# A change to a kernel

A Trainium2 kernel in Tile for eight cores. Each change is traced through the code before it is run; then its result is given, and at the end why.

## The inputs

From the reference program:

~~~python
kernel_name = 'mk_sandwich_d1_jaxref_r4_0ccf14'
_drawn_inputs = setup_float32
def setup_float32(seed: int=0):
    np.random.seed(seed)
    _w = jnp.asarray
    def _L0_attn_setup():
        import jax, jax.numpy as jnp
        import numpy as np
        HIDDEN = 256
        NUM_HEAD = 16
        HEAD_DIM = HIDDEN // NUM_HEAD
        B, S = (2, 512)
        key = jax.random.key(0)
        ks = jax.random.split(key, 9)
        std = 1.0 / np.sqrt(HIDDEN)
        x = jax.random.normal(ks[0], (B, S, HIDDEN), dtype=jnp.float32)
        Wq = jax.random.normal(ks[1], (HIDDEN, HIDDEN), dtype=jnp.float32) * std
        Wk = jax.random.normal(ks[2], (HIDDEN, HIDDEN), dtype=jnp.float32) * std
        Wv = jax.random.normal(ks[3], (HIDDEN, HIDDEN), dtype=jnp.float32) * std
        Wo = jax.random.normal(ks[4], (HIDDEN, HIDDEN), dtype=jnp.float32) * std
        bq = jax.random.normal(ks[5], (HIDDEN,), dtype=jnp.float32) * std
        bk = jax.random.normal(ks[6], (HIDDEN,), dtype=jnp.float32) * std
        bv = jax.random.normal(ks[7], (HIDDEN,), dtype=jnp.float32) * std
        bo = jax.random.normal(ks[8], (HIDDEN,), dtype=jnp.float32) * std
        return {'x': x, 'Wq': Wq, 'bq': bq, 'Wk': Wk, 'bk': bk, 'Wv': Wv, 'bv': bv, 'Wo': Wo, 'bo': bo}
    _L0_attn_in = _L0_attn_setup()
    def _L0_ffn_setup():
        import jax, jax.numpy as jnp
        import numpy as np
        HIDDEN = 256
        INTER = 1024
        key = jax.random.key(0)
        k1, k2, k3, k4, k5 = jax.random.split(key, 5)
        hidden_states = jax.random.normal(k1, (4, 512, HIDDEN), dtype=jnp.float32)
        W1 = jax.random.normal(k2, (HIDDEN, INTER), dtype=jnp.float32) * (1.0 / np.sqrt(HIDDEN))
        b1 = jax.random.normal(k3, (INTER,), dtype=jnp.float32) * 0.02
        W2 = jax.random.normal(k4, (INTER, HIDDEN), dtype=jnp.float32) * (1.0 / np.sqrt(INTER))
        b2 = jax.random.normal(k5, (HIDDEN,), dtype=jnp.float32) * 0.02
        return {'hidden_states': hidden_states, 'W1': W1, 'b1': b1, 'W2': W2, 'b2': b2}
    _L0_ffn_in = _L0_ffn_setup()
    _d = {'L0_attn_x': _L0_attn_in['x'], 'L0_attn_Wq': _L0_attn_in['Wq'], 'L0_attn_bq': _L0_attn_in['bq'], 'L0_attn_Wk': _L0_attn_in['Wk'], 'L0_attn_bk': _L0_attn_in['bk'], 'L0_attn_Wv': _L0_attn_in['Wv'], 'L0_attn_bv': _L0_attn_in['bv'], 'L0_attn_Wo': _L0_attn_in['Wo'], 'L0_attn_bo': _L0_attn_in['bo'], 'L0_ffn_W1': _L0_ffn_in['W1'], 'L0_ffn_b1': _L0_ffn_in['b1'], 'L0_ffn_W2': _L0_ffn_in['W2'], 'L0_ffn_b2': _L0_ffn_in['b2']}
    _x0 = _d['L0_attn_x']
    _d['L0_attn_x'] = jax.random.normal(jax.random.fold_in(jax.random.key(0), 1), (1, 4096, 256), dtype=_x0.dtype)
    del _x0
    return _d
def setup_float32(seed=0):
    import zlib
    import numpy as np
    out = dict(_drawn_inputs(seed))
    spreads = {}
    factors = {'L0_attn_bk': 8.0, 'L0_ffn_b1': 4.787, 'L0_ffn_b2': 3.454}
    for name, (base, spread) in spreads.items():
        noise = np.random.default_rng([zlib.crc32(name.encode()), seed]).standard_normal(out[name].shape)
        drawn = base * np.exp(spread * noise) if base else spread * noise
        out[name] = jnp.asarray(drawn.astype(out[name].dtype))
    for name, factor in factors.items():
        out[name] = (out[name] * factor).astype(out[name].dtype)
    return out
def setup_inputs():
    return {k: jnp.asarray(v).astype(jnp.bfloat16) for k, v in setup_float32(0).items()}
~~~

## The kernel

This version passes the check below.

~~~python
import numpy as np
import concourse.bass as bass
import concourse.tile as tile
from concourse import mybir
BF = mybir.dt.bfloat16
F32 = mybir.dt.float32
ALU = mybir.AluOpType
ACTF = mybir.ActivationFunctionType
NCH = 4
ORDER = [3, 0, 1, 2]
EPS = 1e-5
GROUPS = [list(range(8))]
def input_shard_spec():
    return {}
def _consts():
    import ml_dtypes
    ident = np.eye(128, dtype=np.float32).astype(ml_dtypes.bfloat16)
    p = np.arange(128)
    par = np.stack([(p // 16) % 2 == 0, (p // 16) % 2 == 1], 1).astype(np.float32).astype(ml_dtypes.bfloat16)
    di = np.arange(16)
    mask = np.stack([(8 * di[None, :] + r >= p[:, None]) for r in range(8)], 0)
    mask = mask.transpose(1, 0, 2).astype(np.float32).astype(ml_dtypes.bfloat16)
    return ident, par, mask
DIAG = [
    [(0, 0), (1, 0)],
    [(0, 1), (1, 1), (0, 6)],
    [(0, 2), (1, 2), (0, 4)],
    [(0, 3), (1, 3), (0, 5), (1, 5)],
]
DIAG_HALF = [(1, 4), (1, 6), (0, 7), (1, 7)]
def make_sets(c):
    banks = []
    full = [[(0, t, 0, 128), (1, t, 0, 128)] for t in range(8 * c)]
    diag = [[(b, 8 * c + e, 16 * e, 128 - 16 * e) for b, e in row] for row in [DIAG_HALF] + DIAG]
    for us in (full + diag[1:] + diag[:1] if c == ORDER[0] else diag + full):
        for j in range(4):
            banks.append((j, us, sum(2 * u[3] for u in us)))
    sets, cur = [], []
    for bk_ in banks:
        if len(cur) == 3 or (cur and cur[0][2] != bk_[2]):
            sets.append(cur)
            cur = []
        cur.append(bk_)
    sets.append(cur)
    return sets
def kernel(tc, ins, outs):
    nc = tc.nc
    x = ins["L0_attn_x"]
    out = outs[0]
    ident_np, par_np, mask_np = _consts()
    ident_d = nc.inline_tensor(ident_np, name="c_ident")
    par_d = nc.inline_tensor(par_np, name="c_par")
    mask_d = nc.inline_tensor(mask_np, name="c_mask")
    from contextlib import ExitStack
    with ExitStack() as st:
        cp = st.enter_context(tc.sbuf_pool(name="cp", bufs=1))
        wp = st.enter_context(tc.sbuf_pool(name="wp", bufs=2))
        pp = st.enter_context(tc.sbuf_pool(name="pp", bufs=10))
        ps = st.enter_context(tc.psum_pool(name="ps", bufs=1))
        st.enter_context(tc.manual_schedule())
        xf = x[0]
        xk_v = xf.rearrange("(g i p) d -> g p i d", i=4, p=128)
        xo_v = xf.rearrange("(g r p) d -> g p r d", r=8, p=128)
        xq_v = xf.rearrange("(c p r) d -> c p r d", p=128, r=8)
        xk = [cp.tile([128, 4, 256], BF, name=f"xk{g}") for g in range(2)]
        xo = cp.tile([128, 3, 256], BF, name="xo")
        xq = cp.tile([128, NCH, 256], BF, name="xq")
        ident = cp.tile([128, 128], BF, name="ident")
        wk = cp.tile([128, 2, 256], BF, name="wk")
        wq = cp.tile([128, 2, 256], BF, name="wq")
        wv = cp.tile([128, 2, 256], BF, name="wv")
        bk = cp.tile([128, 2], BF, name="bk")
        par = cp.tile([128, 2], BF, name="par")
        brow = cp.tile([128, 512], BF, name="brow")
        ones0 = cp.tile([128, 512], BF, name="ones0")
        bvB = cp.tile([128, 256], BF, name="bvB")
        mask = cp.tile([128, 16], BF, name="mask")
        epsT = cp.tile([128, 1], F32, name="epsT")
        neghalf = cp.tile([128, 8], F32, name="neghalf")
        scr = cp.tile([128, 2], F32, name="scr")
        c0 = ORDER[0]
        pidA = nc.scalar.partition_id()
        nc.sync.dma_start(out=xk[0][:, 0:1, :], in_=xk_v[0, :, 0:1, :])
        nc.sync.dma_start(out=xk[0][:, 1:4, :], in_=xk_v[0, :, 1:4, :])
        nc.scalar.dma_start(out=xq[:, c0, :].unsqueeze(1), in_=xq_v[c0, :, bass.ds(pidA, 1), :])
        nc.sync.dma_start(out=ident[:], in_=ident_d[:])
        nc.scalar.dma_start(out=xo[:, 0, :].unsqueeze(1), in_=xo_v[1, :, bass.ds(pidA, 1), :])
        nc.sync.dma_start(out=wk[:], in_=ins["L0_attn_Wk"].rearrange("(k p) n -> p k n", p=128))
        nc.sync.dma_start(out=wq[:], in_=ins["L0_attn_Wq"].rearrange("(k p) n -> p k n", p=128))
        nc.vector.memset(epsT[:], EPS)
        nc.vector.memset(brow[:], 0.0)
        nc.vector.memset(ones0[:], 0.0)
        nc.vector.memset(ones0[0:1, :], 1.0)
        nc.sync.dma_start(out=brow[0:1, 0:256], in_=ins["L0_attn_bk"][:].unsqueeze(0))
        nc.sync.dma_start(out=brow[0:1, 256:512], in_=ins["L0_attn_bq"][:].unsqueeze(0))
        nc.sync.dma_start(out=par[:], in_=par_d[:])
        nc.sync.dma_start(out=bk[:], in_=ins["L0_attn_bk"].rearrange("(b p) -> p b", p=128))
        nc.sync.dma_start(out=wv[:], in_=ins["L0_attn_Wv"].rearrange("(k p) n -> p k n", p=128))
        nc.sync.dma_start(out=bvB[:], in_=ins["L0_attn_bv"][:].partition_broadcast(128))
        nc.sync.dma_start(out=xk[1][:], in_=xk_v[1])
        pid = nc.sync.partition_id()
        for G in (1, 2):
            nc.sync.dma_start(out=xo[:, G, :].unsqueeze(1), in_=xo_v[G + 1, :, bass.ds(pid, 1), :])
        for c in ORDER[1:]:
            nc.sync.dma_start(out=xq[:, c, :].unsqueeze(1), in_=xq_v[c, :, bass.ds(pid, 1), :])
        nc.sync.dma_start(out=mask[:].unsqueeze(1), in_=mask_d[:, bass.ds(pid, 1), :])
        V = [cp.tile([128, 4, 16, 32], BF, name=f"V{g}") for g in range(2)]
        KT = [cp.tile([128, 2, 512], BF, name=f"KT{g}") for g in range(2)]
        KVo = [cp.tile([128, 768], BF, name=f"KVo{G}") for G in range(3)]
        KVg = [cp.tile([128, 8, 768], BF, name=f"KVg{G}") for G in range(3)]
        Y = [cp.tile([128, 256], BF, name=f"Y{c}") for c in range(NCH)]
        every = [cp.tile([128, 8, 256], BF, name=f"E{c}") for c in range(NCH)]
        OnT = [cp.tile([128, 16, 32], BF, name=f"OnT{i}") for i in range(2)]
        Qz = {c: cp.tile([128, 2, 2, 128], BF, name=f"Qz{c}") for c in range(NCH)}
        parf = cp.tile([128, 2], F32, name="parf")
        wo = cp.tile([128, 4, 256], BF, name="wo")
        w1 = cp.tile([128, 2, 1024], BF, name="w1")
        w2 = cp.tile([128, 8, 256], BF, name="w2")
        b1p = cp.tile([128, 1024], BF, name="b1p")
        b2p = cp.tile([128, 256], BF, name="b2p")
        def ktile(t, r, b):
            if t < 8:
                return KT[t // 4][r, b, (t % 4) * 128:(t % 4 + 1) * 128]
            return KVg[t // 8 - 1][r, t % 8, b * 128:(b + 1) * 128]
        def vtile(t, head):
            if t < 8:
                return V[t // 4][:, t % 4, head, :]
            return KVg[t // 8 - 1][:, t % 8, 256 + 32 * head:288 + 32 * head]
        def vo(G):
            return KVo[G][:, 256:768].rearrange("p (h d) -> p h d", d=32)
        cc = st.enter_context(tc.collective(
            replica_groups=GROUPS, shared_outs=[k[:] for k in KVg] + [e[:] for e in every], sems=3 + NCH))
        nc.gpsimd.memset(neghalf[:], -0.5)
        nc.gpsimd.memset(vo(0)[:, :, 16:32], 1.0)
        nc.gpsimd.memset(V[0][:, :, :, 16:32], 1.0)
        def rstd(mv, i0, n, tag):
            rs = wp.tile([128, n], F32, tag="rs" + tag, name="rs")
            nc.gpsimd.tensor_scalar(out=rs[:], in0=mv[:, i0:i0 + n, 1], scalar1=EPS, scalar2=None, op0=ALU.add)
            nc.gpsimd.tensor_tensor(out=rs[:], in0=rs[:], in1=neghalf[:, 0:n], op=ALU.pow)
            return rs
        def rstd_sqrt(mv, i0, n, tag):
            rs = wp.tile([128, n], F32, tag="rs" + tag, name="rs")
            nc.scalar.activation(rs[:], mv[:, i0:i0 + n, 1], ACTF.Sqrt, bias=epsT[:])
            return rs
        def bnst(stt, srcs, i0=0):
            for i, src in enumerate(srcs):
                nc.vector.bn_stats(stt[:, i0 + i, :], src)
        def bnag(mv, stt, n, i0=0):
            for i in range(n):
                nc.vector.bn_aggr(mv[:, i0 + i, :], stt[:, i0 + i, :])
        def stats(srcs, mv):
            stt = wp.tile([128, 4, 6], F32, tag="stt", bufs=4, name="stt")
            bnst(stt, srcs)
            bnag(mv, stt, len(srcs))
        def norm(out_, src, mv, rs, i):
            nc.vector.tensor_scalar(out=out_, in0=src, scalar1=mv[:, i, 0:1], scalar2=rs[:, i:i + 1],
                                    op0=ALU.subtract, op1=ALU.mult)
        def mbank():
            return ps.tile([128, 512], F32, tag="m", bufs=1, name="mbank")
        def transposes(dst, xn, n):
            for i in range(n):
                for k in range(2):
                    nc.tensor.transpose(dst[:, k, i * 128:(i + 1) * 128],
                                        xn[:, i, k * 128:(k + 1) * 128], ident[:])
        def vproj(pv, xT, i):
            for k in range(2):
                nc.tensor.matmul(pv, lhsT=xT[:, k, i * 128:(i + 1) * 128], rhs=wv[:, k, :],
                                 start=(k == 0), stop=(k == 1))
        def vevac(dst, pv):
            n = dst.shape[1] if len(dst.shape) == 4 else None
            bv = bvB[:].rearrange("p (h d) -> p h d", d=16)
            if n is None:
                nc.vector.tensor_tensor(out=dst, in0=pv.rearrange("p (h d) -> p h d", d=16), in1=bv, op=ALU.add)
            else:
                nc.vector.tensor_tensor(out=dst, in0=pv.rearrange("p i (h d) -> p i h d", d=16),
                                        in1=bv.unsqueeze(1).to_broadcast([128, n, 16, 16]), op=ALU.add)
        def kproj(pk, xT, b, n0, n):
            for k in range(2):
                nc.tensor.matmul(pk, lhsT=wk[:, k, b * 128:(b + 1) * 128], rhs=xT[:, k, n0:n0 + n],
                                 start=(k == 0), stop=(k == 1))
        def kprojb(pk, xT, n0, n):
            for b in range(2):
                for k in range(2):
                    nc.tensor.matmul(pk[:, b, :], lhsT=wk[:, k, b * 128:(b + 1) * 128], rhs=xT[:, k, n0:n0 + n],
                                     start=(k == 0), stop=False)
                nc.tensor.matmul(pk[:, b, :], lhsT=brow[:, b * 128:(b + 1) * 128], rhs=ones0[:, 0:n],
                                 start=False, stop=True)
        readyK, readyV, readyQ = set(), set(), set()
        def send(G):
            inc = cc.remote_dma_broadcast_einops(KVg[G][:], KVo[G][:], remote_sem=cc.sems[G], repeat="R p f -> S p R f")
            cc.wait_inc(cc.sems[G], inc, acquire=[KVg[G][:]])
            readyK.update(range(8 * G + 8, 8 * G + 16))
            readyV.update(range(8 * G + 8, 8 * G + 16))
        nc.scalar.activation(scr[:, 0:1], epsT[:], ACTF.Sqrt)
        warm = ps.tile([128, 512], F32, tag="o", bufs=1, name="warm")
        def warmup(n):
            for _ in range(n):
                nc.tensor.matmul(warm[:], lhsT=ones0[:, 0:128], rhs=ones0[:], start=True, stop=True)
        warmup(10)
        stA = wp.tile([128, 5, 6], F32, tag="stA", bufs=1, name="stA")
        mvA = wp.tile([128, 4, 2], F32, tag="mvA", bufs=1, name="mvA")
        mvQ = wp.tile([128, 1, 2], F32, tag="mvQ", bufs=1, name="mvQ")
        xnA = wp.tile([128, 2, 256], BF, tag="xnA", bufs=1, name="xnA")
        xnB = wp.tile([128, 3, 256], BF, tag="xnB", bufs=1, name="xnB")
        bnst(stA, [xk[0][:, i, :] for i in range(4)])
        bnag(mvA, stA, 4)
        rsA = rstd_sqrt(mvA, 0, 4, "A")
        nc.vector.bn_stats(stA[:, 4, :], xq[:, c0, :])
        nc.vector.bn_aggr(mvQ[:, 0, :], stA[:, 4, :])
        rsQ = rstd_sqrt(mvQ, 0, 1, "Q")
        nc.scalar.activation(scr[:, 1:2], rsQ[:], ACTF.Exp)
        nc.vector.reciprocal(rsA[:], rsA[:])
        norm(xnA[:, 0, :], xk[0][:, 0, :], mvA, rsA, 0)
        nc.vector.reciprocal(rsQ[:], rsQ[:])
        norm(xnA[:, 1, :], xq[:, c0, :], mvQ, rsQ, 0)
        norm(xnB[:, 0, :], xk[0][:, 1, :], mvA, rsA, 1)
        SA = ps.tile([128, 3, 512], F32, tag="s", bufs=2, name="SA")
        SB = ps.tile([128, 3, 512], F32, tag="s", bufs=2, name="SB")
        ptA = SA[:, 0, :].bitcast(BF)[:, 0:512].rearrange("p (k f) -> p k f", k=2)
        transposes(ptA, xnA, 2)
        xTA = wp.tile([128, 2, 256], BF, tag="xTA", bufs=1, name="xTA")
        nc.vector.tensor_copy(xTA[:], ptA)
        pkA = SA[:, 1, 0:256].rearrange("p (b f) -> p b f", b=2)
        pqA = SA[:, 2, 0:256].rearrange("p (b f) -> p b f", b=2)
        for b in range(2):
            for k in range(2):
                nc.tensor.matmul(pqA[:, b, :], lhsT=wq[:, k, b * 128:(b + 1) * 128], rhs=xTA[:, k, 128:256],
                                 start=(k == 0), stop=False)
            nc.tensor.matmul(pqA[:, b, :], lhsT=brow[:, 256 + b * 128:384 + b * 128], rhs=ones0[:, 0:128],
                             start=False, stop=True)
        kprojb(pkA, xTA, 0, 128)
        for i in (1, 2):
            norm(xnB[:, i, :], xk[0][:, 1 + i, :], mvA, rsA, 1 + i)
        nc.gpsimd.tensor_copy(parf[:], par[:])
        nc.scalar.activation(Qz[c0][:, 0, :, :], pqA, ACTF.Copy, scale=parf[:, 0:1])
        nc.vector.tensor_scalar(out=Qz[c0][:, 1, :, :], in0=pqA, scalar1=parf[:, 1:2], scalar2=None, op0=ALU.mult)
        nc.scalar.copy(KT[0][:, :, 0:128], pkA)
        readyK.add(0)
        readyQ.add(c0)
        def prologue_B():
            ptB = SB[:, 0, :].bitcast(BF)[:, 0:768].rearrange("p (k f) -> p k f", k=2)
            transposes(ptB, xnB, 3)
            xTB = wp.tile([128, 2, 384], BF, tag="xTB", bufs=1, name="xTB")
            nc.vector.tensor_copy(xTB[:], ptB)
            for b in range(2):
                kproj(SB[:, 1 + b, 0:384], xTB, b, 0, 384)
                nc.vector.tensor_scalar(out=KT[0][:, b, 128:512], in0=SB[:, 1 + b, 0:384], scalar1=bk[:, b:b + 1],
                                        scalar2=None, op0=ALU.add)
            readyK.update((1, 2, 3))
            return xTB
        def background(xTB):
            mvC = wp.tile([128, 5, 2], F32, tag="mvC", bufs=1, name="mvC")
            stC = wp.tile([128, 5, 6], F32, tag="stC", bufs=1, name="stC")
            xnC1 = wp.tile([128, 2, 256], BF, tag="xnC1", bufs=1, name="xnC1")
            xnC2 = wp.tile([128, 3, 256], BF, tag="xnC2", bufs=1, name="xnC2")
            src = [xo[:, 0, :]] + [xk[1][:, i, :] for i in range(4)]
            bnst(stC, src[0:2])
            bnag(mvC, stC, 2)
            rsC1 = rstd(mvC, 0, 2, "C1")
            bnst(stC, src[2:5], 2)
            bnag(mvC, stC, 3, 2)
            rsC2 = rstd(mvC, 2, 3, "C2")
            for i in range(2):
                norm(xnC1[:, i, :], src[i], mvC, rsC1, i)
            mbV = ps.tile([128, 512], F32, tag="o", bufs=1, name="mbV")
            pv = mbV[:].rearrange("p (i n) -> p i n", i=2)
            vproj(pv[:, 0, :], xTA, 0)
            vproj(pv[:, 1, :], xTB, 0)
            vevac(V[0][:, 0:2, :, 0:16], pv)
            readyV.update((0, 1))
            yield
            pt = mbank()[:].bitcast(BF)[:, 0:512].rearrange("p (k f) -> p k f", k=2)
            transposes(pt, xnC1, 2)
            xTC1 = wp.tile([128, 2, 256], BF, tag="xTC1", bufs=1, name="xTC1")
            nc.vector.tensor_copy(xTC1[:], pt)
            for i in range(3):
                nc.vector.tensor_scalar(out=xnC2[:, i, :], in0=src[2 + i], scalar1=mvC[:, 2 + i, 0:1],
                                        scalar2=rsC2[:, i:i + 1], op0=ALU.subtract, op1=ALU.mult)
            yield
            pkt = mbank()
            pk = pkt[:].rearrange("p (b f) -> p b f", b=2)
            kprojb(pk, xTC1, 0, 256)
            pvt = ps.tile([128, 512], F32, tag="o", bufs=1, name="pvt")
            pv = pvt[:].rearrange("p (i n) -> p i n", i=2)
            for i in range(2):
                vproj(pv[:, i, :], xTC1, i)
            nc.vector.tensor_copy(KVo[0][:, 0:256].rearrange("p (b f) -> p b f", b=2), pk[:, :, 0:128])
            vevac(vo(0)[:, :, 0:16], pv[:, 0, :])
            send(0)
            nc.vector.tensor_copy(KT[1][:, :, 0:128], pk[:, :, 128:256])
            readyK.add(4)
            nc.gpsimd.memset(V[1][:, :, :, 16:32], 1.0)
            pt = mbank()[:].bitcast(BF)[:, 0:768].rearrange("p (k f) -> p k f", k=2)
            transposes(pt, xnC2, 3)
            xTC2 = wp.tile([128, 2, 384], BF, tag="xTC2", bufs=1, name="xTC2")
            nc.vector.tensor_copy(xTC2[:], pt)
            yield
            pk = mbank()
            kproj(pk[:, 0:384], xTC2, 0, 0, 384)
            nc.vector.tensor_scalar(out=KT[1][:, 0, 128:512], in0=pk[:, 0:384], scalar1=bk[:, 0:1],
                                    scalar2=None, op0=ALU.add)
            pk = ps.tile([128, 512], F32, tag="o", bufs=1, name="pk2")
            kproj(pk[:, 0:384], xTC2, 1, 0, 384)
            vevac(V[1][:, 0, :, 0:16], pv[:, 1, :])
            readyV.add(4)
            nc.vector.tensor_scalar(out=KT[1][:, 1, 128:512], in0=pk[:, 0:384], scalar1=bk[:, 1:2],
                                    scalar2=None, op0=ALU.add)
            readyK.update((5, 6, 7))
            yield
            pv = mbank()[:].rearrange("p (i n) -> p i n", i=2)
            for i in range(2):
                vproj(pv[:, i, :], xTB, 1 + i)
            vevac(V[0][:, 2:4, :, 0:16], pv)
            readyV.update((2, 3))
            yield
            mvD = wp.tile([128, 2, 2], F32, tag="mvD", bufs=1, name="mvD")
            xnD = wp.tile([128, 2, 256], BF, tag="xnD", bufs=1, name="xnD")
            stats([xo[:, 1 + i, :] for i in range(2)], mvD)
            rsD = rstd(mvD, 0, 2, "D")
            yield
            pv = mbank()[:].rearrange("p (i n) -> p i n", i=2)
            for i in range(2):
                vproj(pv[:, i, :], xTC2, i)
            vevac(V[1][:, 1:3, :, 0:16], pv)
            readyV.update((5, 6))
            for G in (1, 2):
                nc.gpsimd.memset(vo(G)[:, :, 16:32], 1.0)
            for i in range(2):
                norm(xnD[:, i, :], xo[:, 1 + i, :], mvD, rsD, i)
            yield
            mb = mbank()
            pt = mb[:].bitcast(BF)[:, 0:512].rearrange("p (k f) -> p k f", k=2)
            transposes(pt, xnD, 2)
            xTD = wp.tile([128, 2, 256], BF, tag="xTD", bufs=1, name="xTD")
            vproj(mb[:, 256:512], xTC2, 2)
            nc.vector.tensor_copy(xTD[:], pt)
            vevac(V[1][:, 3, :, 0:16], mb[:, 256:512])
            readyV.add(7)
            yield
            pk = mbank()[:].rearrange("p (b f) -> p b f", b=2)
            for b in range(2):
                kproj(pk[:, b, :], xTD, b, 0, 256)
            for b in range(2):
                for G in (1, 2):
                    nc.vector.tensor_scalar(out=KVo[G][:, b * 128:(b + 1) * 128],
                                            in0=pk[:, b, (G - 1) * 128:G * 128], scalar1=bk[:, b:b + 1],
                                            scalar2=None, op0=ALU.add)
            yield
            pv = mbank()[:].rearrange("p (i n) -> p i n", i=2)
            for i in range(2):
                vproj(pv[:, i, :], xTD, i)
            for G in (1, 2):
                vevac(vo(G)[:, :, 0:16], pv[:, G - 1, :])
                send(G)
            yield
            late_loads()
            cs = ORDER[1:]
            mv = wp.tile([128, 3, 2], F32, tag="mvq", bufs=1, name="mvq")
            xn = wp.tile([128, 3, 256], BF, tag="xnq", bufs=1, name="xnq")
            stats([xq[:, c, :] for c in cs], mv)
            rs = rstd(mv, 0, 3, "q")
            yield
            for i, c in enumerate(cs):
                norm(xn[:, i, :], xq[:, c, :], mv, rs, i)
            yield
            pt = mbank()[:].bitcast(BF)[:, 0:768].rearrange("p (k f) -> p k f", k=2)
            transposes(pt, xn, 3)
            xT = wp.tile([128, 2, 384], BF, tag="xTq", bufs=1, name="xTq")
            nc.vector.tensor_copy(xT[:], pt)
            yield
            for b in range(2):
                pq = mbank()
                for k in range(2):
                    nc.tensor.matmul(pq[:, 0:384], lhsT=wq[:, k, b * 128:(b + 1) * 128], rhs=xT[:, k, :],
                                     start=(k == 0), stop=False)
                nc.tensor.matmul(pq[:, 0:384], lhsT=brow[:, 256 + b * 128:384 + b * 128], rhs=ones0[:, 0:384],
                                 start=False, stop=True)
                for i, c in enumerate(cs):
                    for q in range(2):
                        nc.vector.tensor_scalar(out=Qz[c][:, q, b, :], in0=pq[:, i * 128:(i + 1) * 128],
                                                scalar1=parf[:, q:q + 1], scalar2=None, op0=ALU.mult)
                yield
                yield
            readyQ.update(cs)
        def late_loads():
            nc.gpsimd.memset(wo[:], 0.0)
            for i in range(2):
                nc.gpsimd.memset(OnT[i][:, :, 16:32], 0.0)
                nc.gpsimd.memset(OnT[i][:, :, 16:17], 1.0)
            nc.gpsimd.memset(b1p[:], 0.0)
            nc.gpsimd.memset(b2p[:], 0.0)
            wo_v = ins["L0_attn_Wo"].rearrange("(b j q d) n -> j b d q n", b=2, j=4, q=2)
            for j in range(4):
                for b in range(2):
                    nc.sync.dma_start(out=wo[32 * j:32 * j + 16, 2 * b:2 * b + 2, :], in_=wo_v[j, b])
            nc.sync.dma_start(out=wo[16:17, 0, :], in_=ins["L0_attn_bo"][:].unsqueeze(0))
            nc.sync.dma_start(out=w1[:], in_=ins["L0_ffn_W1"].rearrange("(k p) n -> p k n", p=128))
            nc.sync.dma_start(out=w2[:], in_=ins["L0_ffn_W2"].rearrange("(k p) n -> p k n", p=128))
            nc.sync.dma_start(out=b1p[0:1, :], in_=ins["L0_ffn_b1"][:].unsqueeze(0))
            nc.sync.dma_start(out=b2p[0:1, :], in_=ins["L0_ffn_b2"][:].unsqueeze(0))
        def scores(c, s):
            S = ps.tile([128, 3, 512], F32, tag="s", bufs=2, name="S")
            offs = [0] * len(s)
            nu = max(len(us) for _, us, _ in s)
            assert c in readyQ
            for k in range(nu):
                for i, (j, us, _) in enumerate(s):
                    if k >= len(us):
                        continue
                    b, t, q0, w = us[k]
                    assert t in readyK, t
                    r = slice(32 * j, 32 * j + 32)
                    nc.tensor.matmul(
                        S[:, i, offs[i]:offs[i] + 2 * w],
                        lhsT=ktile(t, r, b),
                        rhs=Qz[c][r, :, b, q0:q0 + w],
                        start=True, stop=True, tile_position=(32 * j, 0))
                    offs[i] += 2 * w
            return S
        def exps(c, s, S):
            w = s[0][2]
            P = pp.tile([128, 3, 512], BF, tag="P", name="P")
            nc.scalar.activation(P[:, 0:len(s), 0:w], S[:, 0:len(s), 0:w], ACTF.Exp, scale=0.25)
            i = 0
            while i < len(s):
                us = s[i][1]
                n = 1
                while i + n < len(s) and s[i + n][1] == us:
                    n += 1
                off = 0
                runs = []
                for b, t, q0, w_ in us:
                    if t < 8 * c:
                        off += 2 * w_
                        continue
                    if runs and runs[-1][2] == w_:
                        runs[-1][1] += 2
                    else:
                        runs.append([off, 2, w_])
                    off += 2 * w_
                for o, cnt, w_ in runs:
                    ap = P[:, i:i + n, o:o + cnt * w_].rearrange("p n (m w) -> p n m w", w=w_)[:, :, :, 0:16]
                    nc.vector.tensor_tensor(
                        out=ap, in0=ap,
                        in1=mask[:].unsqueeze(1).unsqueeze(1).to_broadcast([128, n, cnt, 16]),
                        op=ALU.mult)
                i += n
            return P
        OTs, started = {}, set()
        def pv_row(c, row, last):
            if c not in OTs:
                OTs[c] = ps.tile([128, 4, 128], F32, tag="o", bufs=1, name="OT")
            OT = OTs[c]
            off = 0
            for b, t, q0, w in row[0][2]:
                assert t in readyV, t
                for q in range(2):
                    for j, (P, i, us) in enumerate(row):
                        nc.tensor.matmul(
                            OT[32 * j:32 * j + 32, 2 * b + q, q0:q0 + w],
                            lhsT=vtile(t, 8 * b + 2 * j + q),
                            rhs=P[:, i, off + q * w:off + (q + 1) * w],
                            start=((c, j) not in started), stop=last,
                            tile_position=(0, 32 * j), skip_group_check=True)
                        started.add((c, j))
                off += 2 * w
        nfront = [0]
        def front(c, OT):
            ot = wp.tile([128, 16, 32], F32, tag="ot", name="ot")
            nc.vector.transpose(out=ot[:].rearrange("p b d -> p (b d)"), in_=OT[:].rearrange("p g q -> p (g q)"))
            rc = wp.tile([128, 16], F32, tag="rc", name="rc")
            nc.vector.reciprocal(rc[:], ot[:, :, 16])
            onT = OnT[nfront[0] % 2]
            nfront[0] += 1
            nc.vector.tensor_tensor(out=onT[:, :, 0:16], in0=ot[:, :, 0:16],
                                    in1=rc[:].unsqueeze(2).to_broadcast([128, 16, 16]), op=ALU.mult)
            On = wp.tile([128, 4, 128], BF, tag="On", name="On")
            nc.vector.transpose(out=On[:].rearrange("p g q -> p (g q)"), in_=onT[:].rearrange("p b d -> p (b d)"))
            return On
        def epilogue_gen(c, On, tail):
            if tail:
                S1 = ps.tile([128, 3, 512], F32, tag="s", bufs=2, name="S1")
                S2 = ps.tile([128, 3, 512], F32, tag="s", bufs=2, name="S2")
                wm = mbank()
                tb = {"a": S1[:, 0, :], "t": S1[:, 1, :], "f0": S2[:, 0, :], "f1": S2[:, 1, :], "g": S2[:, 2, :]}
                def bank(name):
                    return tb[name]
                def warm_(n):
                    for _ in range(n):
                        nc.tensor.matmul(wm[:], lhsT=ones0[:, 0:128], rhs=ones0[:], start=True, stop=True)
                nc.scalar.activation(scr[:, 0:1], epsT[:], ACTF.Sqrt)
            else:
                def bank(name):
                    return mbank()[:]
                def warm_(n):
                    pass
            def rs_of(mv):
                if not tail:
                    return rstd(mv, 0, 1, "e")
                return rstd_sqrt(mv, 0, 1, "e")
            def rs_fin(rs):
                if tail:
                    nc.vector.reciprocal(rs[:], rs[:])
            def ln_res(p, res, out_):
                mv = wp.tile([128, 1, 2], F32, tag="mve", name="mve")
                stats([p], mv)
                rs = rs_of(mv)
                pm = wp.tile([128, 256], F32, tag="pm", name="pm")
                nc.vector.tensor_scalar(out=pm[:], in0=p, scalar1=mv[:, 0, 0:1], scalar2=None, op0=ALU.subtract)
                rs_fin(rs)
                nc.vector.scalar_tensor_tensor(out=out_, in0=pm[:], scalar=rs[:, 0:1], in1=res,
                                               op0=ALU.mult, op1=ALU.add)
            warm_(8)
            yield
            yield
            pa = bank("a")[:, 0:256]
            for g in range(4):
                nc.tensor.matmul(pa, lhsT=On[:, g, :], rhs=wo[:, g, :], start=(g == 0), stop=(g == 3))
            x1 = wp.tile([128, 256], F32, tag="x1", name="x1")
            ln_res(pa, xq[:, c, :], x1[:])
            mv = wp.tile([128, 1, 2], F32, tag="mve", name="mve")
            stats([x1[:]], mv)
            rs = rs_of(mv)
            rs_fin(rs)
            hn = wp.tile([128, 1, 256], BF, tag="hn", name="hn")
            norm(hn[:, 0, :], x1[:], mv, rs, 0)
            warm_(11)
            for _ in range(4):
                yield
            pt = bank("t").bitcast(BF)[:, 0:256].rearrange("p (k f) -> p k f", k=2)
            transposes(pt, hn, 1)
            hT = wp.tile([128, 2, 128], BF, tag="hT", name="hT")
            nc.vector.tensor_copy(hT[:], pt)
            if not tail:
                yield
                yield
            a1 = wp.tile([128, 8, 128], BF, tag="a1", name="a1")
            pfs = {}
            def ffn1_bias(h):
                pfs[h] = bank(f"f{h}").rearrange("p (m q) -> p m q", q=128)
                for m in range(4):
                    mm = 4 * h + m
                    nc.tensor.matmul(pfs[h][:, m, :], lhsT=b1p[:, mm * 128:(mm + 1) * 128], rhs=ones0[:, 0:128],
                                     start=(m == 0), stop=False, skip_group_check=True)
            if tail:
                ffn1_bias(0)
                ffn1_bias(1)
            for h in range(2):
                if not tail:
                    ffn1_bias(h)
                pf = pfs[h]
                for m in range(4):
                    mm = 4 * h + m
                    for k in range(2):
                        nc.tensor.matmul(pf[:, m, :], lhsT=w1[:, k, mm * 128:(mm + 1) * 128],
                                         rhs=hT[:, k, :], start=False, stop=(m == 3 and k == 1),
                                         skip_group_check=True)
                    if m == 1 and not tail:
                        yield
                    if m % 2 == 1:
                        if tail and m == 1:
                            nc.scalar.activation(a1[:, mm - 1:mm + 1, :], pf[:, m - 1:m + 1, :], ACTF.Relu)
                        elif tail:
                            nc.vector.tensor_scalar(out=a1[:, mm - 1:mm + 1, :], in0=pf[:, m - 1:m + 1, :],
                                                    scalar1=0.0, scalar2=None, op0=ALU.max)
                if not tail:
                    nc.vector.tensor_scalar(out=a1[:, 4 * h:4 * h + 4, :], in0=pf, scalar1=0.0, scalar2=None,
                                            op0=ALU.max)
                    yield
            pg = bank("g")[:, 0:256]
            nc.tensor.matmul(pg, lhsT=ones0[:, 0:128], rhs=b2p[:], start=True, stop=False)
            for m in range(8):
                nc.tensor.matmul(pg, lhsT=a1[:, m, :], rhs=w2[:, m, :], start=False, stop=(m == 7))
                if m == 3:
                    yield
            ln_res(pg, x1[:], Y[c][:])
            inc = cc.remote_dma_broadcast_einops(every[c][:], Y[c][:], remote_sem=cc.sems[3 + c],
                                                 repeat="R p f -> S p R f")
            cc.wait_inc(cc.sems[3 + c], inc, acquire=[every[c][:]])
            nc.sync.dma_start(
                out=out[0].rearrange("(c p r) d -> c p r d", p=128, r=8)[c], in_=every[c][:])
            yield
        allsets = []
        for c in ORDER:
            L = make_sets(c)
            allsets += [(c, s, i == len(L) - 1) for i, s in enumerate(L)]
        N = len(allsets)
        S = {0: scores(allsets[0][0], allsets[0][1])}
        xTB = prologue_B()
        bgs = [background(xTB)]
        banks, rows = [], []
        hold = -1
        def bg_step():
            while bgs:
                try:
                    next(bgs[0])
                    return
                except StopIteration:
                    bgs.pop(0)
        for n in range(N):
            c, s, last = allsets[n]
            if n + 1 < N:
                c1, s1, _ = allsets[n + 1]
                while c1 not in readyQ or any(u[1] not in readyK for b_ in s1 for u in b_[1]):
                    print("forced", n)
                    bg_step()
                S[n + 1] = scores(c1, s1)
            P = exps(c, s, S.pop(n))
            avail = 0
            for i, r_ in enumerate(rows):
                if r_[3] + (1 if any(u[3] < 128 or u[1] >= 8 * r_[0] for u in r_[1][0][2]) else 0) < n:
                    avail = i + 1
                else:
                    break
            for i, (j, us, _) in enumerate(s):
                banks.append((P, i, us))
                if len(banks) == 4:
                    rows.append((c, banks, last and i == len(s) - 1, n))
                    banks = []
            bg_step()
            if n == N - 1:
                avail = len(rows)
            if n >= hold and (avail >= 3 or n == N - 1 or (avail and rows[avail - 1][2])):
                for _ in range(avail):
                    c_, row, last_, _ = rows.pop(0)
                    while any(u[1] not in readyV for u in row[0][2]):
                        print("forcedV", n)
                        bg_step()
                    pv_row(c_, row, last_)
                    if last_:
                        bgs.append(epilogue_gen(c_, front(c_, OTs[c_]), n == N - 1))
                        hold = n + 2
                        break
        while bgs:
            bg_step()
~~~

## The check

Each version is built for the chip and then run in the instruction-level simulator with its race detector on. The run must end, and the outputs must be finite and agree with the reference within bounds. A version can fail by a data race, a semaphore race, a deadlock, NaN or inf, wrong values, a read of memory that it has not written, or a refusal by the build. The simulator fills memory that was never written with NaN and refuses most reads of bytes that still belong to an earlier tile. Tile gives a tile its slot at its first write; tiles of one tag take their slots in the order in which the code first writes them, while other ready work may be reordered; a deadlock over slots is found when the kernel is built.

## Change 1, to the kernel above

~~~diff
--- before.py
+++ after.py
@@ -116,6 +116,7 @@
         wo = cp.tile([128, 4, 256], BF, name="wo")
         w1 = cp.tile([128, 2, 1024], BF, name="w1")
         w2 = cp.tile([128, 8, 256], BF, name="w2")
+        zeros = cp.tile([128, 32], BF, name="zeros")
         b1p = cp.tile([128, 1024], BF, name="b1p")
         b2p = cp.tile([128, 256], BF, name="b2p")
         def ktile(t, r, b):
@@ -133,6 +134,17 @@
         nc.gpsimd.memset(neghalf[:], -0.5)
         nc.gpsimd.memset(vo(0)[:, :, 16:32], 1.0)
         nc.gpsimd.memset(V[0][:, :, :, 16:32], 1.0)
+        nc.gpsimd.memset(b1p[:], 0.0)
+        nc.gpsimd.memset(wo[:], 0.0)
+        nc.gpsimd.tensor_copy(parf[:], par[:])
+        nc.gpsimd.memset(V[1][:, :, :, 16:32], 1.0)
+        for G in (1, 2):
+            nc.gpsimd.memset(vo(G)[:, :, 16:32], 1.0)
+        for i in range(2):
+            nc.gpsimd.memset(OnT[i][:, :, 16:32], 0.0)
+            nc.gpsimd.memset(OnT[i][:, :, 16:17], 1.0)
+        nc.gpsimd.memset(b2p[:], 0.0)
+        nc.gpsimd.memset(zeros[:], 0.0)
         def rstd(mv, i0, n, tag):
             rs = wp.tile([128, n], F32, tag="rs" + tag, name="rs")
             nc.gpsimd.tensor_scalar(out=rs[:], in0=mv[:, i0:i0 + n, 1], scalar1=EPS, scalar2=None, op0=ALU.add)
@@ -208,7 +220,7 @@
         nc.vector.bn_stats(stA[:, 4, :], xq[:, c0, :])
         nc.vector.bn_aggr(mvQ[:, 0, :], stA[:, 4, :])
         rsQ = rstd_sqrt(mvQ, 0, 1, "Q")
-        nc.scalar.activation(scr[:, 1:2], rsQ[:], ACTF.Exp)
+        nc.scalar.activation(scr[:, 1:2], epsT[:], ACTF.Exp)
         nc.vector.reciprocal(rsA[:], rsA[:])
         norm(xnA[:, 0, :], xk[0][:, 0, :], mvA, rsA, 0)
         nc.vector.reciprocal(rsQ[:], rsQ[:])
@@ -218,6 +230,7 @@
         SB = ps.tile([128, 3, 512], F32, tag="s", bufs=2, name="SB")
         ptA = SA[:, 0, :].bitcast(BF)[:, 0:512].rearrange("p (k f) -> p k f", k=2)
         transposes(ptA, xnA, 2)
+        warmup(2)
         xTA = wp.tile([128, 2, 256], BF, tag="xTA", bufs=1, name="xTA")
         nc.vector.tensor_copy(xTA[:], ptA)
         pkA = SA[:, 1, 0:256].rearrange("p (b f) -> p b f", b=2)
@@ -229,17 +242,17 @@
             nc.tensor.matmul(pqA[:, b, :], lhsT=brow[:, 256 + b * 128:384 + b * 128], rhs=ones0[:, 0:128],
                              start=False, stop=True)
         kprojb(pkA, xTA, 0, 128)
+        ptB = SB[:, 0, :].bitcast(BF)[:, 0:768].rearrange("p (k f) -> p k f", k=2)
+        transposes(ptB, xnB, 3)
+        warmup(1)
         for i in (1, 2):
             norm(xnB[:, i, :], xk[0][:, 1 + i, :], mvA, rsA, 1 + i)
-        nc.gpsimd.tensor_copy(parf[:], par[:])
         nc.scalar.activation(Qz[c0][:, 0, :, :], pqA, ACTF.Copy, scale=parf[:, 0:1])
         nc.vector.tensor_scalar(out=Qz[c0][:, 1, :, :], in0=pqA, scalar1=parf[:, 1:2], scalar2=None, op0=ALU.mult)
         nc.scalar.copy(KT[0][:, :, 0:128], pkA)
         readyK.add(0)
         readyQ.add(c0)
         def prologue_B():
-            ptB = SB[:, 0, :].bitcast(BF)[:, 0:768].rearrange("p (k f) -> p k f", k=2)
-            transposes(ptB, xnB, 3)
             xTB = wp.tile([128, 2, 384], BF, tag="xTB", bufs=1, name="xTB")
             nc.vector.tensor_copy(xTB[:], ptB)
             for b in range(2):
@@ -289,7 +302,6 @@
             send(0)
             nc.vector.tensor_copy(KT[1][:, :, 0:128], pk[:, :, 128:256])
             readyK.add(4)
-            nc.gpsimd.memset(V[1][:, :, :, 16:32], 1.0)
             pt = mbank()[:].bitcast(BF)[:, 0:768].rearrange("p (k f) -> p k f", k=2)
             transposes(pt, xnC2, 3)
             xTC2 = wp.tile([128, 2, 384], BF, tag="xTC2", bufs=1, name="xTC2")
@@ -323,8 +335,6 @@
                 vproj(pv[:, i, :], xTC2, i)
             vevac(V[1][:, 1:3, :, 0:16], pv)
             readyV.update((5, 6))
-            for G in (1, 2):
-                nc.gpsimd.memset(vo(G)[:, :, 16:32], 1.0)
             for i in range(2):
                 norm(xnD[:, i, :], xo[:, 1 + i, :], mvD, rsD, i)
             yield
@@ -383,12 +393,6 @@
                 yield
             readyQ.update(cs)
         def late_loads():
-            nc.gpsimd.memset(wo[:], 0.0)
-            for i in range(2):
-                nc.gpsimd.memset(OnT[i][:, :, 16:32], 0.0)
-                nc.gpsimd.memset(OnT[i][:, :, 16:17], 1.0)
-            nc.gpsimd.memset(b1p[:], 0.0)
-            nc.gpsimd.memset(b2p[:], 0.0)
             wo_v = ins["L0_attn_Wo"].rearrange("(b j q d) n -> j b d q n", b=2, j=4, q=2)
             for j in range(4):
                 for b in range(2):
@@ -452,6 +456,10 @@
                 OTs[c] = ps.tile([128, 4, 128], F32, tag="o", bufs=1, name="OT")
             OT = OTs[c]
             off = 0
+            if (c, 0) in started:
+                for _ in range(2):
+                    nc.tensor.matmul(OT[0:32, :, :].rearrange("p g q -> p (g q)"), lhsT=zeros[:], rhs=ones0[:],
+                                     start=False, stop=False, tile_position=(0, 0), skip_group_check=True)
             for b, t, q0, w in row[0][2]:
                 assert t in readyV, t
                 for q in range(2):
@@ -482,7 +490,9 @@
                 S1 = ps.tile([128, 3, 512], F32, tag="s", bufs=2, name="S1")
                 S2 = ps.tile([128, 3, 512], F32, tag="s", bufs=2, name="S2")
                 wm = mbank()
-                tb = {"a": S1[:, 0, :], "t": S1[:, 1, :], "f0": S2[:, 0, :], "f1": S2[:, 1, :], "g": S2[:, 2, :]}
+                S3 = ps.tile([128, 512], F32, tag="o", bufs=1, name="S3")
+                tb = {"a": S1[:, 0, :], "t": S1[:, 1, :], "f0": S1[:, 2, :], "f1": S2[:, 0, :], "f2": S2[:, 1, :],
+                      "f3": S2[:, 2, :], "g": S3[:]}
                 def bank(name):
                     return tb[name]
                 def warm_(n):
@@ -510,7 +520,7 @@
                 rs_fin(rs)
                 nc.vector.scalar_tensor_tensor(out=out_, in0=pm[:], scalar=rs[:, 0:1], in1=res,
                                                op0=ALU.mult, op1=ALU.add)
-            warm_(8)
+            warm_(6)
             yield
             yield
             pa = bank("a")[:, 0:256]
@@ -535,37 +545,36 @@
                 yield
                 yield
             a1 = wp.tile([128, 8, 128], BF, tag="a1", name="a1")
+            nq = 4 if tail else 2
+            mq = 8 // nq
             pfs = {}
             def ffn1_bias(h):
-                pfs[h] = bank(f"f{h}").rearrange("p (m q) -> p m q", q=128)
-                for m in range(4):
-                    mm = 4 * h + m
+                pfs[h] = bank(f"f{h}")[:, 0:mq * 128].rearrange("p (m q) -> p m q", q=128)
+                for m in range(mq):
+                    mm = mq * h + m
                     nc.tensor.matmul(pfs[h][:, m, :], lhsT=b1p[:, mm * 128:(mm + 1) * 128], rhs=ones0[:, 0:128],
                                      start=(m == 0), stop=False, skip_group_check=True)
             if tail:
-                ffn1_bias(0)
-                ffn1_bias(1)
-            for h in range(2):
+                for h in range(nq):
+                    ffn1_bias(h)
+            for h in range(nq):
                 if not tail:
                     ffn1_bias(h)
                 pf = pfs[h]
-                for m in range(4):
-                    mm = 4 * h + m
+                for m in range(mq):
+                    mm = mq * h + m
                     for k in range(2):
                         nc.tensor.matmul(pf[:, m, :], lhsT=w1[:, k, mm * 128:(mm + 1) * 128],
-                                         rhs=hT[:, k, :], start=False, stop=(m == 3 and k == 1),
+                                         rhs=hT[:, k, :], start=False, stop=(m == mq - 1 and k == 1),
                                          skip_group_check=True)
                     if m == 1 and not tail:
                         yield
-                    if m % 2 == 1:
-                        if tail and m == 1:
-                            nc.scalar.activation(a1[:, mm - 1:mm + 1, :], pf[:, m - 1:m + 1, :], ACTF.Relu)
-                        elif tail:
-                            nc.vector.tensor_scalar(out=a1[:, mm - 1:mm + 1, :], in0=pf[:, m - 1:m + 1, :],
-                                                    scalar1=0.0, scalar2=None, op0=ALU.max)
+                dst = a1[:, mq * h:mq * (h + 1), :]
+                if tail and h % 2 == 0:
+                    nc.scalar.activation(dst, pf, ACTF.Relu)
+                else:
+                    nc.vector.tensor_scalar(out=dst, in0=pf, scalar1=0.0, scalar2=None, op0=ALU.max)
                 if not tail:
-                    nc.vector.tensor_scalar(out=a1[:, 4 * h:4 * h + 4, :], in0=pf, scalar1=0.0, scalar2=None,
-                                            op0=ALU.max)
                     yield
             pg = bank("g")[:, 0:256]
             nc.tensor.matmul(pg, lhsT=ones0[:, 0:128], rhs=b2p[:], start=True, stop=False)
@@ -620,8 +629,9 @@
             bg_step()
             if n == N - 1:
                 avail = len(rows)
-            if n >= hold and (avail >= 3 or n == N - 1 or (avail and rows[avail - 1][2])):
-                for _ in range(avail):
+            if n >= hold:
+                take = avail if n == N - 1 else min(avail, 1 if len(rows) < 5 else 2)
+                for _ in range(take):
                     c_, row, last_, _ = rows.pop(0)
                     while any(u[1] not in readyV for u in row[0][2]):
                         print("forcedV", n)
~~~

### Trace

1. Hunks, in order.
 - `zeros` [128,32] BF is added in `cp`.
 - GPSIMD memsets of `b1p`, `wo`, V[1], `vo(1)`, `vo(2)`, `OnT` and `b2p`, and the `parf` copy, move to the front; the memset of `zeros` is added there.
 - The Exp table preload reads `epsT` instead of `rsQ`.
 - `warmup(2)` and `warmup(1)` are added, writing `warm` (PSUM tag "o", bufs=1).
 - `ptB` and `transposes(ptB, xnB, 3)` move from `prologue_B` to just after `kprojb(pkA, ...)`.
 - `pv_row` gains two zero matmuls into OT[0:32].
 - The tail epilogue gains `S3` (tag "o") and four FFN quarters; `warm_(8)` becomes `warm_(6)`.
 - The main loop drops the `avail >= 3` batching; `take` is 1 or 2 rows per trip.

2. Early memsets. Does any consumer lose its writer? `parf` is copied from `par` after the sync DMA of `par` has been issued, and its readers come later. `wo`, `b1p` and `b2p` are zeroed before the DMAs of `late_loads` overwrite parts of them, and Tile orders that overlap. V[1][..., 16:32] and `vo(G)` are disjoint from the 0:16 columns that `vevac` writes. All targets are SBUF, so GPSIMD is legal. This closes.

3. Exp preload. `epsT` is memset before `nc.scalar.activation(scr[:, 0:1], epsT[:], ACTF.Sqrt)`, and `scr` is never read. This closes.

4. Moved transposes. Are all three blocks of `xnB` written before they are read? Before the new position only `norm(xnB[:, 0, :], xk[0][:, 0 + 1, :], ...)` has run, which is block 0 (the code prints the source as `xk[0][:, 1, :]`). `transposes(ptB, xnB, 3)` reads i = 0, 1, 2. The lines `for i in (1, 2): norm(xnB[:, i, :], ...)` now stand after it, so dependency tracking makes them a write after a read. `xnB` has bufs=1 and its own tag, and nothing else writes blocks 1 and 2. The PE would therefore read unwritten bytes (NaN in the simulator), and `xTB` and KT[0][..., 256:512] would be built from them. This is a fault when the kernel runs. Whether the kernel gets as far as running is decided by the slot tags below.

5. Zero matmuls. lhsT `zeros` is [128,32], rhs `ones0` is [128,512], and the output is 32 partitions × 512 fp32, one bank. The tile position (0,0) matches output partition 0. With `start=False` the Trainium skill's PSUM page has the write add where the bit is set and overwrite where it is clear. A set column gains 0. A clear column becomes 0 with its bit set, and later products add to that 0. For c = 0, 1, 2 the first row is DIAG_HALF with partial columns, and this still holds. The guard `(c, 0) in started` puts it after the first `start=True` of quadrant 0. The values are safe.

6. Tail banks. "s" takes 2×3 banks, "m" 1 and "o" 1, which makes 8. `S3` is first written at `pg`, after `front` has read the last OT. `f0` to `f3` take four distinct banks, and each quarter is 2×128 fp32 = 1 KiB. With mq = 2 and nq = 4, mm covers 0 to 7. ACT and DVE read different banks on alternate h. For the non-tail case mq = 4 and nq = 2, as before. This closes.

7. Main loop. Tag "o" has one slot, shared by `warm`, `mbV`, `pvt`, `pk2`, OT and `S3`. Does OT's first write now fall among the background's uses? The first chunk is c = 3 and begins with full rows: `us = [(0,t,0,128),(1,t,0,128)]`, four banks per row, three banks per set.
 - n=0: scores for set 1 need t = 0, 1, which are ready. `bg_step` runs section 1: `mbV` is written and read, and readyV = {0,1}. No complete row exists.
 - n=1: set 2 holds banks 6-8, t = 1, 2, ready, so nothing is forced. The fourth bank completes row t=0, appended with r_[3]=1. `bg_step` runs section 2 (`mbank` only). At this trip's scan `rows` was empty, so avail = 0.
 - n=2: set 3 holds banks 9-11, t = 2, ready. The scan sees row 0: every w is 128 and t=0 < 24, so the extra is 0, and 1 < 2 gives avail = 1. `bg_step` runs section 3: `pvt` takes "o", `vproj` fills both halves, `vevac(vo(0)..., pv[:, 0, :])` reads only half 0, and it yields. Then n >= hold (-1) and take = min(1, 1) = 1. t=0 is in readyV, so `pv_row(3, row0, False)` creates OT and writes it.

8. At that point `pvt` is not finished. Its half 1 is read in section 4 by `vevac(V[1][:, 0, :, 0:16], pv[:, 1, :])`, which is emitted at n=3. OT's first matmul therefore waits for the release of `pvt`, which needs that later `vevac`.
 In section 4 the DVE order is: `tensor_scalar` of the `kproj` result in `mbank`, then the `vevac`. That `kproj` is a PE instruction emitted after the OT matmul under `manual_schedule`. PE waits at OT, DVE waits for `kproj`, and `kproj` sits behind OT.

9. Could reordering of the ready work break the ring? Section 4 also has `pk = ps.tile([128, 512], F32, tag="o", bufs=1, name="pk2")`, first written after OT in code order. Tiles of one tag are first written in code order, so `pk2` must wait until OT is released. OT is released only after `front` of chunk 3, which needs rows t = 4 to 7. Their scores read KT[1][:, 1, 128:512], written from `pk2`: row t=5 needs it for b = 1. So OT waits on `pk2` and `pk2` waits on OT, whatever the engine order. This cycle is certain.

10. Did the removed condition prevent it? Rows 0, 1 and 2 complete at n = 1, 2 and 3, so `avail >= 3` first held at n = 4. By then section 4 (n=3) had finished with `pvt` and `pk2`, and sections 5 onward use only `mbank`. The removed test was what kept OT behind them. Nothing printed in the new loop replaces it, and `hold` is still -1.

11. P buffers. At one row per trip against 0.75 produced, the backlog stays a few rows and below the ten `pp` slots. No further cycle comes from there.

12. Weighing. Two certain faults stand: the transposes read `xnB` blocks 1 and 2 before they are written, which shows when instructions execute, and the single "o" slot is taken by OT between `pvt` and `pk2`, a cycle over slots. A slot cycle is found at build, before any simulated read. The forecast is a deadlock first, with the unwritten read second.

Verdict before the run: it deadlocks (chance of passing: 2 in 100).

### Result

The version deadlocked.

~~~text
concourse.bass_interp.DeadlockException: Deadlock detected!
Tile OT_379 (needed by I-380, InstMatmult from kernel.py::467) is waiting for a slot of tag 'o' of pool 'ps' (bufs=1); all of that tag's slots are held by pvt_360.
If the tiles on a line above must be live at the same time, raise bufs= for their tag or give some of them another tag.
Core 0, ins I-381, InstMatmult from kernel.py::467 deadlocked waiting for instruction I-380, InstMatmult from kernel.py::467 to start in instruction I-381
Core 0, ins I-382, InstMatmult from kernel.py::467 deadlocked waiting for instruction I-380, InstMatmult from kernel.py::467 to start in instruction I-382
Core 0, ins I-384, InstMatmult from kernel.py::467 deadlocked waiting for instruction I-382, InstMatmult from kernels/tile_own_2
~~~

## Trying a fix

Steps 7 to 10 found it: OT_379, needed by I-380, wants the one slot of 'o' that pvt_360 holds, whose last read comes later. OT must wait until the n=3 step has finished pvt and pk2. Step 6 names no such fault; step 4's early xnB read is mended too.

~~~diff
--- before.py
+++ after.py
@@ -243,9 +243,9 @@
                              start=False, stop=True)
         kprojb(pkA, xTA, 0, 128)
+        for i in (1, 2):
+            norm(xnB[:, i, :], xk[0][:, 1 + i, :], mvA, rsA, 1 + i)
         ptB = SB[:, 0, :].bitcast(BF)[:, 0:768].rearrange("p (k f) -> p k f", k=2)
         transposes(ptB, xnB, 3)
         warmup(1)
-        for i in (1, 2):
-            norm(xnB[:, i, :], xk[0][:, 1 + i, :], mvA, rsA, 1 + i)
         nc.scalar.activation(Qz[c0][:, 0, :, :], pqA, ACTF.Copy, scale=parf[:, 0:1])
         nc.vector.tensor_scalar(out=Qz[c0][:, 1, :, :], in0=pqA, scalar1=parf[:, 1:2], scalar2=None, op0=ALU.mult)
@@ -599,5 +599,5 @@
         bgs = [background(xTB)]
         banks, rows = [], []
-        hold = -1
+        hold = 3
         def bg_step():
             while bgs:
~~~

With `hold = 3`, OT is first written after the n=3 `bg_step`, when `pvt` and `pk2` have had their last reads. Only three rows wait then, over four of the ten P slots. Both missing `norm` calls now precede the transposes of `xnB`. The early `SB` is released in `prologue_B`, before set 1 needs its slot. The remaining risk is in the zero matmuls and the tail banks; it looks small. Chance of passing: 88 in 100.

The patched version passed the check.

The pass confirms `hold = 3` and the swapped `norm` loop together; neither was run alone, and the patched version was not run on a chip. The patch cures the fault for the check. It gives up the first `pv_row` at n=2 and the transposes of `xnB` issued ahead of the last two `norm` calls; those transposes still stand ahead of the first scores, and the first `pv_row` moves to n=3. Row-by-row taking, the zero matmuls and the four quarters remain.

## Why change 1 failed

Two rules decide the case: under `manual_schedule` each engine keeps the order of the code, which closes the ring of step 8 that the message shows, and, as stated with the check, tiles of one tag are first written in the order of the code, which closes the cycle of step 9. With one slot, the last read of each tile must not depend on anything that stands behind the next tile's first write. Before the change, `avail >= 3` first held at n=4, one trip after the stage of `background` that finishes with `pvt` and `pk2`.

On a chip. The build stops while the instructions are being ordered, so no program exists and nothing reaches a chip.

The trace in hindsight. The forecast was right, by the real cause; steps 7 and 8 decided it, and recounting gives the same trips.

Step 1 is false in "`take` is 1 or 2 rows per trip": `min(avail, ...)` also gives 0, and at n == N - 1 it is `avail`.

Step 9 is false in one detail: row t=4 reads KT[1] columns 0:128, which come from `pkt` in the third stage and not from `pk2`. Rows t = 5 to 7 read what `pk2` supplies for b = 1, and that is enough for the cycle.

Step 4's second fault, `xnB` blocks 1 and 2 transposed before their `norm`, follows from the code, but no run showed it: the first version deadlocked, and the patched version has the loop before the transposes. The `zeros` matmuls and `S3` remain in the patched version and pass, which agrees with steps 5 and 6, for the simulator only.

To carry over. When a change lets a consumer start earlier in a software pipeline, list every tile of its single-slot tag in emission order, and check that the last read of each depends on nothing that stands behind the first write of the next. Start with the reads left for after a `yield`: one emitted later than that write is safe only if nothing it needs is behind the write.
